# A change to a kernel

A Trainium2 kernel in raw Bass. Each change is traced through the code before it is run; then its result is given, and at the end why.

## The inputs

From the reference program:

~~~python
kernel_name = 'mk_seq_postln_d4_jaxref_r8_6eb67b'
~~~

The reference program's inputs, by name, type and shape:

~~~text
L0_attn_x: float32 [16, 256, 128]
L0_attn_Wq: float32 [128, 128]
L0_attn_bq: float32 [128]
L0_attn_Wk: float32 [128, 128]
L0_attn_bk: float32 [128]
L0_attn_Wv: float32 [128, 128]
L0_attn_bv: float32 [128]
L0_attn_Wo: float32 [128, 128]
L0_attn_bo: float32 [128]
L0_ffn_router_w: float32 [128, 8]
L0_ffn_w1: float32 [8, 128, 512]
L0_ffn_b1: float32 [8, 512]
L0_ffn_w2: float32 [8, 512, 128]
L0_ffn_b2: float32 [8, 128]
L1_attn_W: float32 [384, 128]
L1_attn_b: float32 [384]
L1_ffn_W_r: float32 [128, 128]
L1_ffn_W_k: float32 [128, 128]
L1_ffn_W_v: float32 [128, 128]
L1_ffn_mu_r: float32 [128]
L1_ffn_mu_k: float32 [128]
L2_attn_Wq: float32 [128, 128]
L2_attn_Wk: float32 [128, 128]
L2_attn_Wv: float32 [128, 128]
L2_attn_Wo: float32 [128, 128]
L2_ffn_W_r: float32 [128, 128]
L2_ffn_W_k: float32 [128, 128]
L2_ffn_W_v: float32 [128, 128]
L2_ffn_mu_r: float32 [128]
L2_ffn_mu_k: float32 [128]
L3_attn_W_q: float32 [128, 64]
L3_attn_W_k: float32 [128, 64]
L3_attn_W_v: float32 [128, 64]
L3_attn_W_o: float32 [64, 128]
L3_ffn_gate_w: float32 [16, 128]
L3_ffn_w1: float32 [16, 128, 512]
L3_ffn_w2: float32 [16, 512, 128]
~~~

## The kernel

This version passes the check below. Parts that the changes do not touch are left out, as marked.

~~~python
from contextlib import ExitStack
import numpy as np
import concourse.bass as bass
from concourse import mybir
P = 128
D = 128
SEQS = 16
S = 256
TILES = SEQS * S // P
HEADS = 16
DH = D // HEADS
SLOTS = 4
# ... lines 13 to 34 left out
    def __init__(self, n, slot, least, turn):
        self.n, self.slot, self.least, self.turn = n, slot, least, turn
    def back(self, k):
        return self.n - (k if isinstance(self.n, int) else min(k, self.least))
def sweep(eng, lags, step, n=SEQS, lead=0):
    def peeled(s):
        step(lambda k: Seq(s - k, (s - k) % SLOTS, s - k, (s - k) // SLOTS) if 0 <= s - k < n else None)
    first = lags - 1 + lead
    full = n - first
    for s in range(first):
        peeled(s)
    with eng.Fori(0, full // SLOTS) as i:
        for c in range(SLOTS):
            s0 = first + c
            step(lambda k: Seq(SLOTS * i + (s0 - k), (s0 - k) % SLOTS, s0 - k,
                               i + (s0 - k) // SLOTS))
    for s in range(first + full // SLOTS * SLOTS, n + lags - 1):
        peeled(s)
def wait(eng, sem, n):
    if isinstance(n, int) and n <= 0:
        return
    eng.wait_ge(sem, n)
def wait_apart(eng, sem, n, passed):
    wait(eng, sem, n)
    eng.sem_inc(passed, 1)
def post_norm_stack(nc, x, mats, cols, rows, router0, pack0,
                    w_l3, wo_l3, gate, pack3, out):
    with ExitStack() as ctx:
        def sb(name, shape, dt=F32, at=ctx):
            return at.enter_context(nc.sbuf_tensor(name, shape, dt))
        def sem(name):
            return ctx.enter_context(nc.semaphore(name))
        xg = sb("xg", [P, TILES, D])
        wm = sb("wm", [P, len(MATS), D])
        cv = sb("cv", [P, len(COLS)])
        row1 = sb("row1", [1, len(ROWS) * D])
        rowb = sb("rowb", [P, len(ROWS), D])
        ident = sb("ident", [P, P])
        ident16 = sb("ident16", [P, P], BF16)
        ones = sb("ones", [P, P])
        upto = sb("upto", [P, 2, P])
        hide_k = sb("hide_k", [P, P], BF16)
        hide_q = sb("hide_q", [P, P], BF16)
        half = sb("half", [P, 2])
        omu = sb("omu", [P, 4])
        xs = [sb(f"xs{i}", [P, 2, D]) for i in range(SLOTS)]
        xt = [sb(f"xt{i}", [P, 1 + S]) for i in range(SLOTS)]
        res = [sb(f"res{i}", [P, 2, D]) for i in range(SLOTS)]
        st = [sb(f"st{i}", [P, 2, 6]) for i in range(SLOTS)]
        mv = [sb(f"mv{i}", [P, 2, 2]) for i in range(SLOTS)]
        ve = [sb(f"ve{i}", [P, 2, 1]) for i in range(SLOTS)]
        rstd = [sb(f"rstd{i}", [P, 2, 1]) for i in range(SLOTS)]
        zero_col = sb("zero_col", [P, 1])
        EM = max(E0, E3)
        NG = GROUPS0 + 1
        LD = 64
        rw0 = sb("rw0", [P, E0])
        rw3 = sb("rw3", [P, E3])
        wl = sb("wl", [P, 3, LD])
        wo = sb("wo", [P, D])
        iota_e = sb("iota_e", [P, EM])
        iota_g = sb("iota_g", [P, NG])
        base0 = sb("base0", [P, 2, E0])
        base3 = sb("base3", [P, 2, E3])
        dump = sb("dump", [P, TILES])
# ... lines 100 to 109 stand in the diff
            parts = [sb(f"parts{i}", [P, 3, 2, S], BF16, mem) for i in range(2)]
            mx = [sb(f"mx{i}", [P, 2, HEADS], F32, mem) for i in range(2)]
            mr = [sb(f"mr{i}", [P, 2, HEADS], F32, mem) for i in range(2)]
            mp = [sb(f"mp{i}", [P, 2, 3, HEADS], BF16, mem) for i in range(2)]
            mt = [sb(f"mt{i}", [96, P], BF16, mem) for i in range(2)]
            ob = sb("ob", [P, 4, S], F32, mem)
            rc = [sb(f"rc{i}", [P, 2, HEADS], F32, mem) for i in range(2)]
            on = [sb(f"on{i}", [P, 2, D], F32, mem) for i in range(2)]
            ont = [sb(f"ont{i}", [P, S], F32, mem) for i in range(2)]
            xb = [sb(f"xb{i}", [P, 2, D], F32, mem) for i in range(SLOTS)]
        scr = nc.dram_tensor("scr", (SLOTS, 3, 2, P, S), BF16).ap()
        def psum(name, shape, dt=F32):
            return ctx.enter_context(nc.psum_tensor(name, shape, dt))
        p0 = psum("p0", [P, 512])
        p1 = psum("p1", [P, 512])
        pt = psum("pt", [P, 2, 512])
        pm = psum("pm", [P, 2, 512])
        po = psum("po", [P, 2, 512])
        passed = sem("passed")
        consts = sem("consts")
        consts_v = sem("consts_v")
        w_in = sem("w_in")
        x_in = sem("x_in")
        rows_ps = sem("rows_ps")
        rows_sb = sem("rows_sb")
        x_loaded = [sem(f"x_loaded{i}") for i in range(SLOTS)]
        xt_ps = sem("xt_ps")
        xt_sb = sem("xt_sb")
        res_sb = sem("res_sb")
        ln_st = sem("ln_st")
        ln_mv = sem("ln_mv")
        ln_ve = sem("ln_ve")
        ln_rs = sem("ln_rs")
        ln_x = sem("ln_x")
        out_done = sem("out_done")
        qk_ps = sem("qk_ps")
        v_ps = sem("v_ps")
        qk_sb = sem("qk_sb")
        v_sb = sem("v_sb")
        part1 = sem("part1")
        rest1 = sem("rest1")
        part2 = sem("part2")
        part3 = sem("part3")
        to_scr = sem("to_scr")
        stacked = [sem(f"stacked{i}") for i in range(SLOTS)]
        ms_ps = sem("ms_ps")
        ms_max = sem("ms_max")
        m_parts = sem("m_parts")
        mt_ps = sem("mt_ps")
        mt_sb = sem("mt_sb")
        mrows = [sem(f"mrows{i}") for i in range(SLOTS)]
        ts_ps = sem("ts_ps")
        e_sb = sem("e_sb")
        pv_ps = sem("pv_ps")
        o_sb = sem("o_sb")
        ot_ps = sem("ot_ps")
        o_rc = sem("o_rc")
        o_rc2 = sem("o_rc2")
        o_nrm = sem("o_nrm")
        ont_ps = sem("ont_ps")
        ont_sb = sem("ont_sb")
        y_ps = sem("y_ps")
        xb_sb = sem("xb_sb")
# ... lines 173 to 178 stand in the diff
        def col(name):
            return cv[:, COLS.index(name):COLS.index(name) + 1]
        def row(name):
            return rowb[:, ROWS.index(name), :]
        def load_x(sp, q, done, normed):
            sp.wait_ge(ln_x, 2 * normed) if normed else sp.wait_ge(x_in, 16)
            wait_apart(sp, xt_ps, done + q.back(3), passed)
            sp.dma_start(xs[q.slot][:, :, :], xg[:, bass.ds(2 * q.n, 2), :]).then_inc(x_loaded[q.slot], 16)
        def transpose_x(pe, q, done):
            pe.wait_ge(x_loaded[q.slot], 16 * (done // SLOTS + q.turn + 1))
            pe.transpose(p0[:, 0:P], xs[q.slot][:, 0, :], ident[:, :])
            pe.transpose(p0[:, P:S], xs[q.slot][:, 1, :], ident[:, :]).then_inc(xt_ps, 1)
        def copy_xt(act, q, done):
            act.wait_ge(xt_ps, done + q.n + 1)
            nc.scalar.copy(xt[q.slot][:, 1:1 + S], p0[:, 0:S]).then_inc(xt_sb, 1)
        def norm_stats(dve, q, done):
            dve.wait_ge(res_sb, done + q.n + 1)
            for t in range(2):
                nc.vector.bn_stats(st[q.slot][:, t, :], res[q.slot][:, t, :]).then_inc(ln_st, 1)
            for t in range(2):
                wait_apart(dve, ln_st, 2 * (done + q.n) + 1 + t, passed)
                nc.vector.bn_aggr(mv[q.slot][:, t, :], st[q.slot][:, t, :]).then_inc(ln_mv, 1)
        def norm_rstd(pool, q, done):
            wait_apart(pool, ln_mv, 2 * (done + q.n + 1), passed)
            nc.gpsimd.tensor_scalar(ve[q.slot][:, :, :], mv[q.slot][:, :, 1:2], EPS, None,
                                    ALU.add).then_inc(ln_ve, 1)
            pool.wait_ge(ln_ve, done + q.n + 1)
            nc.gpsimd.tensor_tensor(rstd[q.slot][:, :, :], ve[q.slot][:, :, :],
                                    half[:, :].unsqueeze(2), ALU.pow).then_inc(ln_rs, 1)
        def norm_apply(dve, q, done):
            dve.wait_ge(ln_rs, done + q.n + 1)
            for t in range(2):
                nc.vector.tensor_scalar(xg[:, bass.ds(2 * q.n + t, 1), :], res[q.slot][:, t:t + 1, :],
                                        mv[q.slot][:, t, 0:1], rstd[q.slot][:, t, :],
                                        ALU.subtract, ALU.mult).then_inc(ln_x, 1)
        T0 = 3
        V0 = T0 + 1
        def heads_sync(sp, a, g, n):
            def step(at):
                if (q := at(0)):
                    load_x(sp, q, g, n)
# ... lines 220 to 233 stand in the diff
                        src = scr[q.slot, 3 - n_rows // DH, 1].rearrange("(d h) k -> d (h k)", h=HEADS)
                        sp.dma_start(ks[q.slot][first:first + n_rows, :, :].rearrange("r h k -> r (h k)"),
                                     src.unsqueeze(0).to_broadcast([n_rows // DH, DH, HEADS * S])
                                     ).then_inc(stacked[q.slot], 16)
            sweep(sp, 6, step)
        def heads_tensor(pe, a, g, causal, layer):
            def scores_t(q, j, u):
                b, kt = j // 2, j % 2
                pe.wait_ge(stacked[q.slot], SPLITS * (a // SLOTS + q.turn + 1))
                pe.wait_ge(mrows[q.slot], 32 * (a // SLOTS + q.turn + 1))
                wait(pe, e_sb, 16 * (a + q.n) + 2 * j + u - 1)
                for i in (2 * u, 2 * u + 1):
                    h = 4 * b + i
                    dst = pt[:, i // 2, (i % 2) * S:(i % 2) * S + S]
                    lhs = ks[q.slot][:, h, kt * P:kt * P + P]
                    rhs = qs[q.slot][:, h, :]
                    if not causal:
                        last = pe.matmul(dst, lhs, rhs, start=True, stop=True)
                        continue
                    d0 = kt * P
                    pe.matmul(dst[:, d0:d0 + P], ident16[:, :], hide_k[:, :], start=True, stop=False)
                    last = pe.matmul(dst[:, d0:d0 + P], lhs, rhs[:, d0:d0 + P], start=False, stop=True)
                    if kt == 0:
                        last = pe.matmul(dst[:, P:S], lhs, rhs[:, P:S], start=True, stop=True)
                last.then_inc(ts_ps, 1)
            def scores_m(q, j, u):
                b, qt = j // 2, j % 2
                if j == 0:
                    pe.wait_ge(stacked[q.slot], SPLITS * (a // SLOTS + q.turn + 1))
                wait(pe, ms_max, 16 * (a + q.n) + 2 * j + u - 1)
# ... lines 264 to 271 stand in the diff
                    d0 = qt * P
                    if qt == 1:
                        pe.matmul(dst[:, 0:P], lhs, rhs[:, 0:P], start=True, stop=True)
                    pe.matmul(dst[:, d0:d0 + P], ident16[:, :], hide_q[:, :], start=True, stop=False)
                    last = pe.matmul(dst[:, d0:d0 + P], lhs, rhs[:, d0:d0 + P], start=False, stop=True)
                last.then_inc(ms_ps, 1)
            def times_v(q, j):
                b, kt = j // 2, j % 2
                pe.wait_ge(e_sb, 16 * (a + q.n) + 2 * j + 2)
                pe.wait_ge(v_sb, 2 * (a + q.n + 1))
                if j == 0:
                    wait(pe, o_sb, a + q.n)
                lo = kt * P if causal else 0
                for i in range(4):
                    c0 = (b % 2) * S
                    last = pe.matmul(po[32 * i:32 * i + 32, b // 2, c0 + lo:c0 + S],
                                     va[q.slot][:, kt, 4 * b + i, :], ex[j % 2][:, i, lo:S],
                                     start=(kt == 0), stop=(kt == 1))
                last.then_inc(pv_ps, 1)
            def between(at, j, u):
                if (j, u) == (0, 0) and (q := at(0)):
                    wait(pe, v_sb, 2 * (a + q.n))
                    wait(pe, ont_sb, a + q.back(3))
                    transpose_x(pe, q, g)
                if (j, u) == (0, 1) and (q := at(2)):
                    wait(pe, res_sb, n_of(layer) + q.back(1))
                    if at(1):
                        pe.wait_ge(qk_sb, 2 * (a + at(1).n + 1))
                    wait_apart(pe, m_parts, 4 * (a + q.n + 1), passed)
                    pe.transpose(p1[0:96, :].bitcast(BF16)[:, 0:P],
                                 mp[q.slot % 2][:, :, :, :].rearrange("p t c h -> p (t c h)"),
                                 ident16[:, :]).then_inc(mt_ps, 1)
                if j == 1 and (q := at(0)):
                    xq = xt[q.slot][:, 1:1 + S]
                    if u == 0:
                        pe.wait_ge(xt_sb, g + q.n + 1)
                        if at(2):
                            pe.wait_ge(mt_sb, a + at(2).n + 1)
                        else:
                            wait(pe, qk_sb, 2 * (a + q.n))
                        wait(pe, res_sb, n_of(layer) + q.back(3))
                        pe.matmul(p1[:, 0:S], mat(f"q{layer}"), xq, start=True, stop=True)
                    else:
                        pe.matmul(p1[:, S:2 * S], mat(f"k{layer}"), xq, start=True, stop=True).then_inc(qk_ps, 1)
                if (j, u) == (2, 0) and (q := at(0)):
                    for t in range(2):
                        last = pe.matmul(p0[:, t * P:t * P + P], xt[q.slot][:, 1 + t * P:1 + t * P + P],
                                         mat(f"v{layer}"), start=True, stop=True)
                    last.then_inc(v_ps, 1)
                if j == 5 and (q := at(3)):
                    if u == 0:
                        pe.wait_ge(o_sb, a + q.n + 1)
                        if at(4):
                            pe.wait_ge(res_sb, n_of(layer) + at(4).n + 1)
                        if at(0):
                            pe.wait_ge(v_sb, 2 * (a + at(0).n + 1))
                            pe.wait_ge(qk_sb, 2 * (a + at(0).n + 1))
                    for b in range(4):
                        last = pe.transpose((p0, p1)[u][:, b * P:b * P + P], ob[:, b, u * P:u * P + P], ident[:, :])
                    if u == 1:
                        last.then_inc(ot_ps, 1)
                if (j, u) == (6, 1) and (q := at(3)):
                    pe.wait_ge(o_nrm, 2 * (a + q.n + 1))
                    for t in range(2):
                        last = pe.transpose(p0[:, t * P:t * P + P], on[q.slot % 2][:, t, :], ident[:, :])
                    last.then_inc(ont_ps, 1)
# ... lines 338 to 356 left out
        def heads_scalar(act, a, g, causal):
# ... lines 358 to 365 left out
            def step(at):
                for j in range(8):
# ... lines 368 to 376 left out
                    if j == 0 and (q := at(2)):
                        act.wait_ge(mt_ps, a + q.n + 1)
                        wait(act, ts_ps, 16 * (a + q.back(1)))
                        nc.scalar.copy(mt[q.slot % 2][:, :], p1[0:96, :].bitcast(BF16)[:, 0:P]).then_inc(mt_sb, 1)
# ... lines 381 to 392 left out
        def heads_vector(dve, a, n, causal, layer):
            def row_max(q, j):
                b, qt = j // 2, j % 2
                if j == 0:
                    wait(dve, m_parts, 4 * (a + q.back(1)))
                hi = P if causal and qt == 0 else S
                for u in range(2):
                    dve.wait_ge(ms_ps, 16 * (a + q.n) + 2 * j + u + 1)
                    nc.vector.tensor_reduce(mx[q.slot % 2][:, qt, 4 * b + 2 * u:4 * b + 2 * u + 2],
                                            pm[:, u, :].rearrange("p (b k) -> p b k", k=S)[:, :, 0:hi],
                                            AX.X, ALU.max).then_inc(ms_max, 1)
            def step(at):
                for j in range(8):
# ... lines 406 to 412 left out
                            dve.wait_ge(xb_sb, q.n + 1)
                            nc.vector.tensor_tensor(res[q.slot][:, :, :], y, xb[q.slot][:, :, :],
                                                    ALU.add).then_inc(res_sb, 1)
                        else:
                            nc.vector.tensor_tensor(res[q.slot][:, :, :], y,
                                                    xg[:, bass.ds(2 * q.n, 2), :], ALU.add).then_inc(res_sb, 1)
                        norm_stats(dve, q, n)
                    if j == 1 and (q := at(0)):
                        dve.wait_ge(qk_ps, a + q.n + 1)
                        wait(dve, part3, a + q.back(1))
                        c = float(DH) ** -0.5
                        if layer == 0:
                            nc.vector.tensor_scalar(qk[q.slot % 2][:, 0, :], p1[:, 0:S], col("bq0"), c,
                                                    ALU.add, ALU.mult).then_inc(qk_sb, 1)
                            nc.vector.tensor_scalar(qk[q.slot % 2][:, 1, :], p1[:, S:2 * S], col("bk0"), None,
                                                    ALU.add).then_inc(qk_sb, 1)
                        else:
                            nc.vector.tensor_scalar(qk[q.slot % 2][:, 0, :], p1[:, 0:S], c, None,
                                                    ALU.mult).then_inc(qk_sb, 1)
                            nc.vector.tensor_copy(qk[q.slot % 2][:, 1, :], p1[:, S:2 * S]).then_inc(qk_sb, 1)
                    if j == 2 and (q := at(0)):
                        dve.wait_ge(v_ps, a + q.n + 1)
                        for t in range(2):
                            v = p0[:, t * P:t * P + P].rearrange("p (h d) -> p h d", h=HEADS)
                            dst = va[q.slot][:, t, :, 0:DH]
                            if layer == 0:
                                nc.vector.tensor_tensor(dst, v, row("bv0").rearrange("p (h d) -> p h d", h=HEADS),
                                                        ALU.add).then_inc(v_sb, 1)
                            else:
                                nc.vector.tensor_copy(dst, v).then_inc(v_sb, 1)
                    if j == 2 and (q := at(4)):
                        norm_apply(dve, q, n)
                    if j == 5 and (q := at(3)):
                        dve.wait_ge(ot_ps, a + q.n + 1)
                        for t, bank in ((0, p0), (1, p1)):
                            o = bank[:, :].rearrange("p (h d) -> p h d", d=32)
                            r = rc[q.slot % 2][:, t, :]
                            if layer == 2:
                                nc.vector.tensor_scalar(r.unsqueeze(2), o[:, :, DH:DH + 1], 1e-12, None,
                                                        ALU.max).then_inc(o_rc, 1)
                                dve.wait_ge(o_rc, 2 * q.n + t + 1)
                                nc.vector.reciprocal(r, r).then_inc(o_rc2, 1)
                            else:
                                nc.vector.reciprocal(r.unsqueeze(2), o[:, :, DH:DH + 1]).then_inc(o_rc2, 1)
                        for t, bank in ((0, p0), (1, p1)):
                            dve.wait_ge(o_rc2, 2 * (a + q.n) + t + 1)
                            o = bank[:, :].rearrange("p (h d) -> p h d", d=32)
                            nc.vector.tensor_tensor(on[q.slot % 2][:, t, :].rearrange("p (h d) -> p h d", h=HEADS),
                                                    o[:, :, 0:DH],
                                                    rc[q.slot % 2][:, t, :].unsqueeze(2).to_broadcast([P, HEADS, DH]),
                                                    ALU.mult).then_inc(o_nrm, 1)
                if (q := at(1)):
                    s = q.slot % 2
                    k = 4 * (a + q.n)
                    dve.wait_ge(ms_max, 16 * (a + q.n + 1))
                    wait(dve, mt_ps, a + q.back(1))
                    nc.vector.tensor_scalar(mp[s][:, :, 0, :], mx[s][:, :, :], -1.0, None,
                                            ALU.mult).then_inc(m_parts, 1)
                    dve.wait_ge(m_parts, k + 1)
                    nc.vector.scalar_tensor_tensor(mr[s][:, :, :], mx[s][:, :, :], -1.0, mp[s][:, :, 0, :],
                                                   ALU.mult, ALU.subtract).then_inc(m_parts, 1)
                    dve.wait_ge(m_parts, k + 2)
                    nc.vector.tensor_copy(mp[s][:, :, 1, :], mr[s][:, :, :]).then_inc(m_parts, 1)
                    dve.wait_ge(m_parts, k + 3)
                    nc.vector.tensor_tensor(mp[s][:, :, 2, :], mr[s][:, :, :], mp[s][:, :, 1, :],
# ... lines 478 to 483 stand in the diff
                if (q := at(0)):
                    s = q.slot % 2
                    pool.wait_ge(part1, a + q.n + 1)
                    nc.gpsimd.tensor_tensor(rem[s][:, :, :], qk[s][:, :, :], parts[s][:, 0, :, :],
                                            ALU.subtract).then_inc(rest1, 1)
                    pool.wait_ge(part2, a + q.n + 1)
                    nc.gpsimd.tensor_tensor(parts[s][:, 2, :, :], rem[s][:, :, :], parts[s][:, 1, :, :],
                                            ALU.subtract).then_inc(part3, 1)
                if layer == 0 and (q := at(3)):
                    pool.wait_ge(x_in, 16)
                    pool.wait_ge(rows_sb, len(ROWS))
                    wait(pool, res_sb, q.back(3))
                    for t in range(2):
                        ins = nc.gpsimd.tensor_tensor(xb[q.slot][:, t:t + 1, :], xg[:, bass.ds(2 * q.n + t, 1), :],
                                                      row("bo0").unsqueeze(1), ALU.add)
                    ins.then_inc(xb_sb, 1)
            sweep(pool, 5, step)
        pt0, pt1, pm0, pm1, po0, po1 = (b[:, i, :] for b in (pt, pm, po) for i in range(2))
        with ExitStack() as mem:
            kq = [sb(f"kq{i}", [P, 2, S], F32, mem) for i in range(2)]
            v1 = [sb(f"v1_{i}", [P, 2, D], F32, mem) for i in range(2)]
            vn = [sb(f"vn{i}", [P, 2, D], F32, mem) for i in range(2)]
            e1 = [sb(f"e1_{i}", [P, 2, S], F32, mem) for i in range(2)]
            m1 = [sb(f"m1_{i}", [P, 2], F32, mem) for i in range(2)]
            nb1 = [sb(f"nb1_{i}", [P, 2], F32, mem) for i in range(2)]
            sum1 = [sb(f"sum1_{i}", [P, 2], F32, mem) for i in range(2)]
            inv1 = [sb(f"inv1_{i}", [P, 2], F32, mem) for i in range(2)]
        kq_ps, kq_sb, v1_ps, v1_sb = sem("kq_ps"), sem("kq_sb"), sem("v1_ps"), sem("v1_sb")
        s1_ps, s1_max, s1_nb, e1_sb = sem("s1_ps"), sem("s1_max"), sem("s1_nb"), sem("e1_sb")
        inv1_sb, vn_sb, y1_ps = sem("inv1_sb"), sem("vn_sb"), sem("y1_ps")
        def single_tensor(pe, g, n):
            def step(at):
                if (q := at(1)):
                    s = q.slot % 2
                    pe.wait_ge(kq_sb, 2 * (q.n + 1))
                    wait(pe, e1_sb, 2 * q.n)
                    for t in range(2):
                        last = pe.matmul(pt1[:, t * S:t * S + S], kq[s][:, 1, t * P:t * P + P], kq[s][:, 0, :],
                                         start=True, stop=True)
                    last.then_inc(s1_ps, 1)
                if (q := at(0)):
                    wait(pe, xt_sb, g + q.n)
                    transpose_x(pe, q, g)
                if (q := at(2)):
                    s = q.slot % 2
                    pe.wait_ge(vn_sb, 2 * (q.n + 1))
                    wait(pe, res_sb, n + q.n)
                    for i in range(2):
                        for t in range(2):
                            last = pe.matmul(po0[:, i * P:i * P + P], e1[s][:, t, i * P:i * P + P],
                                             vn[s][:, t, :], start=(t == 0), stop=(t == 1))
                    last.then_inc(y1_ps, 1)
                if (q := at(0)):
                    pe.wait_ge(xt_sb, g + q.n + 1)
                    wait(pe, kq_sb, 2 * q.n)
                    xq = xt[q.slot][:, 1:1 + S]
                    pe.matmul(p1[:, 0:S], mat("q1"), xq, start=True, stop=True)
                    pe.matmul(p1[:, S:2 * S], mat("k1"), xq, start=True, stop=True).then_inc(kq_ps, 1)
                    wait(pe, v1_sb, q.n)
                    for t in range(2):
                        last = pe.matmul(pt0[:, t * P:t * P + P], xq[:, t * P:t * P + P], mat("v1"),
                                         start=True, stop=True)
                    last.then_inc(v1_ps, 1)
            sweep(pe, 4, step)
        def single_scalar(act, g):
# ... lines 549 to 841 left out
        seen = [sb(f"seen{i}", [P, EM], BF16) for i in range(SLOTS)]
# ... lines 843 to 1182 left out
                                                None, ALU.add).then_inc(yt_sb, 1)
                    else:
                        nc.vector.tensor_copy(yt[q.slot % 2][:, 0:T], po0[:, 0:T]).then_inc(yt_sb, 1)
                if (q := at(3)):
                    dve.wait_ge(ye_ps, a + q.n + 1)
                    wait(dve, grp_out[q.slot], 16 * (a // SLOTS + q.turn))
                    nc.vector.tensor_copy(ye[q.slot][0:m, 0:k, :],
                                          po1[0:m, 0:k * D].rearrange("p (t d) -> p t d", t=k)).then_inc(ye_sb, 1)
            sweep(dve, 4, step, n)
        at_row = [sb(f"at_row{i}", [P, 2, 2], U32) for i in range(SLOTS)]
        wrow = [sb(f"wrow{i}", [P, 2, 2]) for i in range(SLOTS)]
        yr = [sb(f"yr{i}", [P, 2, 2, D]) for i in range(SLOTS)]
        part = [sb(f"part{i}", [P, 2, D]) for i in range(2)]
        row_at, wrow_sb, part_sb = (sem(s) for s in ("row_at", "wrow_sb", "part_sb"))
        gathered = [sem(f"gathered{i}") for i in range(SLOTS)]
        def gather_pool(pool, a, n, choices, rows, outs_done, got):
            for s in grp_out:
                pool.wait_ge(s, outs_done // SLOTS)
            def step(at):
                if (q := at(3)):
                    norm_rstd(pool, q, n)
                if (q := at(1)):
                    pool.wait_ge(row_at, a + q.n + 1)
                    wait_apart(pool, res_sb, n + q.back(3), passed)
                    for t in range(2):
                        for i in range(choices):
                            pool.indirect_dma_start(
                                out=yr[q.slot][:, t, i, :], out_offset=None, in_=rows,
                                in_offset=bass.IndirectOffsetOnAxis(ap=at_row[q.slot][:, t, i:i + 1], axis=0)
                            ).then_inc(gathered[q.slot], 16)
            sweep(pool, 5, step)
        def gather_vector(dve, a, n, choices, got):
            def step(at):
                if (q := at(4)):
                    norm_apply(dve, q, n)
                if (q := at(0)):
                    wait(dve, gathered[q.slot], got // SLOTS + 32 * choices * q.turn)
                    nc.vector.tensor_copy(at_row[q.slot][:, :, 0:choices],
                                          places[:, bass.ds(2 * q.n, 2), 0:choices]).then_inc(row_at, 1)
                    nc.vector.tensor_copy(wrow[q.slot][:, :, 0:choices],
                                          weight[:, bass.ds(2 * q.n, 2), 0:choices]).then_inc(wrow_sb, 1)
                if (q := at(2)):
                    dve.wait_ge(wrow_sb, a + q.n + 1)
                    dve.wait_ge(gathered[q.slot], got // SLOTS + 32 * choices * (q.turn + 1))
                    src = xg[:, bass.ds(2 * q.n, 2), :]
                    if choices == 2:
                        for t in range(2):
                            nc.vector.scalar_tensor_tensor(part[q.slot % 2][:, t:t + 1, :], yr[q.slot][:, t, 0:1, :],
                                                           wrow[q.slot][:, t, 0:1], src[:, t:t + 1, :],
                                                           ALU.mult, ALU.add).then_inc(part_sb, 1)
                        dve.wait_ge(part_sb, 2 * (q.n + 1))
                        src = part[q.slot % 2][:, :, :]
                    for t in range(2):
                        last = nc.vector.scalar_tensor_tensor(res[q.slot][:, t:t + 1, :],
                                                              yr[q.slot][:, t, choices - 1:choices, :],
                                                              wrow[q.slot][:, t, choices - 1:choices],
                                                              src[:, t:t + 1, :], ALU.mult, ALU.add)
                    last.then_inc(res_sb, 1)
                    norm_stats(dve, q, n)
            sweep(dve, 5, step)
        def store_out(sp, n):
            def step(at):
                if (q := at(4)):
                    sp.wait_ge(ln_x, 2 * (n + q.n + 1))
                    sp.dma_start(out[bass.ds(2 * q.n, 2)].rearrange("t p d -> p t d"),
                                 xg[:, bass.ds(2 * q.n, 2), :]).then_inc(out_done, 16)
# ... lines 1249 to 1255 stand in the diff
            sp.dma_start(xg[:, :, :], x.rearrange("t p d -> p t d")).then_inc(x_in, 16)
            sp.dma_start(wm[:, :, :], mats.rearrange("p (m d) -> p m d", d=D)).then_inc(w_in, 16)
            sp.dma_start(cv[:, :], cols).then_inc(w_in, 16)
            sp.dma_start(row1[:, :], rows).then_inc(w_in, 16)
            sp.dma_start(rw0[:, :], router0).then_inc(w_in, 16)
            sp.dma_start(rw3[:, :], gate).then_inc(w_in, 16)
            sp.dma_start(wl[:, :, :], w_l3.rearrange("p (m d) -> p m d", d=LD)).then_inc(w_in, 16)
            for t in range(2):
                sp.dma_start(wo[t * LD:t * LD + LD, :], wo_l3).then_inc(w_in, 16)
            sp.wait_ge(consts, CONSTS)
            sp.dma_start(xs3[0:E3 * CAP3, :].rearrange("n d -> (n d)").rearrange("(e p k) -> p e k", p=P, e=E3),
                         zt[:, :].unsqueeze(1).to_broadcast([P, E3, CAP3])).then_inc(zeroed, 16)
            sp.dma_start(xs0[E0 * ROOM0:E0 * ROOM0 + 8 * S, :].rearrange("(e p r) d -> p e (r d)", p=P, e=8),
                         zt[:, 0:2 * D].unsqueeze(1).to_broadcast([P, 8, 2 * D])).then_inc(zeroed, 16)
            heads_sync(sp, 0, 0, 0)
            load_x_routed(sp, N, N, 0, 64)
            list_sync(sp)
            experts_sync(sp, 0, True)
            load_x_only(sp, 4, 2 * N, 2 * N)
            load_x_only(sp, 4, 3 * N, 3 * N)
            heads_sync(sp, N, 4 * N, 4 * N)
            load_x_only(sp, 4, 5 * N, 5 * N)
            load_x_only(sp, 4, 6 * N, 6 * N)
            load_x_routed(sp, 7 * N, 7 * N, 64 * N, 32)
            experts_sync(sp, NG, False)
            store_out(sp, 7 * N)
        @block.tensor
        def _(pe):
            pe.wait_ge(w_in, W_IN)
            pe.wait_ge(consts, CONSTS)
            pe.wait_ge(consts_v, CONSTS_V)
            pe.matmul(po0[:, 0:3 * D], ones[0:1, :], row1[:, :], start=True, stop=True).then_inc(rows_ps, 1)
            pe.wait_ge(rows_sb, len(ROWS))
            heads_tensor(pe, 0, 0, False, 0)
            route_tensor(pe, 0, N, E0, rw0)
            list_tensor(pe)
            experts_tensor(pe, 0, S, NG)
            single_tensor(pe, 2 * N, 2 * N)
            mixing_tensor(pe, 0, 3 * N, 1)
            heads_tensor(pe, N, 4 * N, True, 2)
            mixing_tensor(pe, N, 5 * N, 2)
            linear_tensor(pe, 6 * N, 6 * N)
            route_tensor(pe, N, 7 * N, E3, rw3)
            experts_tensor(pe, NG, CAP3, E3)
        @block.scalar
        def _(act):
            heads_scalar(act, 0, 0, False)
            route_scalar(act, 0, N, E0)
            experts_scalar(act, 0, S, NG, True)
            single_scalar(act, 2 * N)
            mixing_scalar(act, 0, 3 * N)
            heads_scalar(act, N, 4 * N, True)
            mixing_scalar(act, N, 5 * N)
            linear_scalar(act, 6 * N)
            route_scalar(act, N, 7 * N, E3)
            experts_scalar(act, NG, CAP3, E3, False)
        @block.vector
        def _(dve):
            for i in range(SLOTS):
# ... lines 1315 to 1320 stand in the diff
            dve.wait_ge(rows_ps, 1)
            for i in range(len(ROWS)):
                nc.vector.tensor_copy(rowb[:, i, :], po0[:, i * D:i * D + D]).then_inc(rows_sb, 1)
            dve.wait_ge(rows_sb, len(ROWS))
            dve.wait_ge(consts_v, CONSTS_V)
            dve.wait_ge(x_in, 16)
            heads_vector(dve, 0, 0, False, 0)
            route_vector(dve, 0, E0, 2, base0)
            list_vector(dve)
            experts_vector(dve, 0, S, NG, True)
            gather_vector(dve, 0, N, 2, 0)
            single_vector(dve, 2 * N)
            mixing_vector(dve, 0, 3 * N, 3 * N, 1)
            heads_vector(dve, N, 4 * N, True, 2)
            mixing_vector(dve, N, 5 * N, 5 * N, 2)
            linear_vector(dve, 6 * N)
            dve.wait_ge(wt_sb, 5 * N)
            route_vector(dve, N, E3, 1, base3)
            experts_vector(dve, NG, CAP3, E3, False)
            gather_vector(dve, N, 7 * N, 1, 64 * N)
        @block.gpsimd
        def _(pool):
            g = nc.gpsimd
            for t, v in ((ident, 0.0), (ones, 1.0), (upto, 1.0), (hide_k, 0.0), (hide_q, 0.0), (half, -0.5),
# ... lines 1345 to 1351 stand in the diff
                                pattern=[[-1, P]], channel_multiplier=1).then_inc(consts, 1)
            for t in (upto[:, 0, :], upto16[:, :]):
                g.affine_select(out=t, in_=t, compare_op=ALU.is_ge, fill=0.0, base=0,
                                pattern=[[1, P]], channel_multiplier=-1).then_inc(consts, 1)
            g.affine_select(out=hide_k[:, :], in_=hide_k[:, :], compare_op=ALU.is_ge, fill=HIDE, base=0,
                            pattern=[[1, P]], channel_multiplier=-1).then_inc(consts, 1)
            g.affine_select(out=hide_q[:, :], in_=hide_q[:, :], compare_op=ALU.is_ge, fill=HIDE, base=0,
                            pattern=[[-1, P]], channel_multiplier=1).then_inc(consts, 1)
            ig = {"allow_small_or_imprecise_dtypes": True}
            g.iota(iota_e[:, :], [[1, EM]], base=0, channel_multiplier=0, **ig).then_inc(consts, 1)
            g.iota(iota_g[:, :], [[1, NG]], base=0, channel_multiplier=0, **ig).then_inc(consts, 1)
            g.iota(dump[:, :], [[P, TILES]], base=DUMP, channel_multiplier=1, **ig).then_inc(consts, 1)
            g.iota(base0[:, :, :], [[0, 2], [ROOM0, E0]], base=-1, channel_multiplier=0, **ig).then_inc(consts, 1)
            g.iota(base3[:, :, :], [[0, 2], [CAP3, E3]], base=-1, channel_multiplier=0, **ig).then_inc(consts, 1)
            heads_pool(pool, 0, 0, 0)
            route_pool(pool, 0, 2, xs0)
            gather_pool(pool, 0, N, 2, ys0, 16 * NG, 0)
            norm_pool(pool, 2 * N, 4, 2)
            mixing_pool(pool, 0, 3 * N)
            heads_pool(pool, N, 4 * N, 2)
            mixing_pool(pool, N, 5 * N)
            norm_pool(pool, 6 * N, 4, 2)
            route_pool(pool, N, 1, xs3)
            gather_pool(pool, N, 7 * N, 1, ys3, 16 * (NG + E3), 64 * N)
_INS = ["x", "mats", "cols", "rows", "router0", "pack0", "w_l3", "wo_l3", "gate", "pack3"]
def kernel(**inputs):
    import numpy as _np
    import concourse.bacc as _bacc
    from concourse import mybir as _mybir
    from concourse.bass_utils import run_bass_kernel_spmd as _run
    a = {k: _np.asarray(v) for k, v in inputs.items()}
    def turned(w):
        return w.T
    def by_dim(w):
        return w.reshape(HEADS, DH, D).transpose(1, 0, 2).reshape(D, D).T
    def col_by_dim(b):
        return b.reshape(HEADS, DH).T.reshape(D)
    def by_chunk(w):
        return w.reshape(-1, FC, P, D).transpose(0, 2, 1, 3).reshape(-1, P, FC * D)
    w1 = a["L1_attn_W"]
    b1 = a["L1_attn_b"]
    mats = [by_dim(a["L0_attn_Wq"]), by_dim(a["L0_attn_Wk"]), turned(a["L0_attn_Wv"]), turned(a["L0_attn_Wo"]),
            turned(w1[0:D]), turned(w1[D:2 * D]), turned(w1[2 * D:3 * D]),
            turned(a["L1_ffn_W_r"]), turned(a["L1_ffn_W_k"]), turned(a["L1_ffn_W_v"]),
            by_dim(a["L2_attn_Wq"]), by_dim(a["L2_attn_Wk"]), turned(a["L2_attn_Wv"]), turned(a["L2_attn_Wo"]),
            turned(a["L2_ffn_W_r"]), turned(a["L2_ffn_W_k"]), turned(a["L2_ffn_W_v"])]
    cols = [col_by_dim(a["L0_attn_bq"]), col_by_dim(a["L0_attn_bk"]), b1[0:D], b1[D:2 * D],
            a["L1_ffn_mu_r"], a["L1_ffn_mu_k"], a["L2_ffn_mu_r"], a["L2_ffn_mu_k"]]
    laid = {
        "x": a["L0_attn_x"].reshape(TILES, P, D),
        "mats": _np.concatenate(mats, axis=1),
        "cols": _np.stack(cols, axis=1),
        "rows": _np.concatenate([a["L0_attn_bv"], a["L0_attn_bo"], b1[2 * D:3 * D]]).reshape(1, 3 * D),
        "router0": a["L0_ffn_router_w"],
        "pack0": _np.concatenate([a["L0_ffn_w1"], by_chunk(a["L0_ffn_w2"]),
                                  a["L0_ffn_b1"].reshape(E0, FC, P).transpose(0, 2, 1),
                                  a["L0_ffn_b2"].reshape(E0, D, 1)], axis=2),
        "w_l3": _np.concatenate([a["L3_attn_W_q"], a["L3_attn_W_k"], a["L3_attn_W_v"]], axis=1),
        "wo_l3": a["L3_attn_W_o"],
        "gate": a["L3_ffn_gate_w"].T,
        "pack3": _np.concatenate([a["L3_ffn_w1"], by_chunk(a["L3_ffn_w2"])], axis=2),
    }
    nc = _bacc.Bacc("TRN2", target_bir_lowering=False, num_devices=1)
    arrays, args = {}, []
    for name in _INS:
        v = _np.ascontiguousarray(laid[name])
        arrays[f"in_{name}"] = v
# ... lines 1419 to 1423 left out
~~~

## The check

Each version is built for the chip and then run in the instruction-level simulator with its race detector on. The run must end, and the outputs must be finite and agree with the reference within bounds. A version can fail by a data race, a semaphore race, a deadlock, NaN or inf, wrong values, a read of memory that it has not written, or a refusal by the build. The simulator fills memory that was never written with NaN and refuses most reads of bytes that still belong to an earlier tile. The race detector takes semaphore waits and drains, with what follows from them, as order. Queue order serves between TensorE's matmuls and transposes, except in the row-tile case below; on another engine it does not order a compute instruction's write after an earlier compute instruction's read, whatever the distance. It also counts as data races, when nothing orders them, two engines on one PSUM bank and 32-partition quadrant, reads included; two matmuls from different row tiles of one tiling mode into one bank and quadrant; and two Pool instructions in which different Q7 cores both read or both write the same 16 partitions, the cores being counted from each operand's start partition. A wait on an engine's compute instruction covers its earlier compute instructions. Most reads of SBUF or PSUM bytes last written under another tensor's name are refused, padding included.

## Change 1, to the kernel above

~~~diff
--- before.py
+++ after.py
@@ -100,10 +100,11 @@
         upto16 = sb("upto16", [P, P], BF16)
         ones16 = sb("ones16", [P, P], BF16)
         zt = sb("zt", [P, CAP3])
-        ks = [sb(f"ks{i}", [51, HEADS, S], BF16) for i in range(SLOTS)]
+        STACK, MAX_AT = 48, 96
+        ks = [sb(f"ks{i}", [MAX_AT + 3, HEADS, S], BF16) for i in range(SLOTS)]
         va = [sb(f"va{i}", [P, 2, HEADS, 32]) for i in range(SLOTS)]
         with ExitStack() as mem:
-            qs = [sb(f"qs{i}", [51, HEADS, S], BF16, mem) for i in range(SLOTS)]
+            qs = [sb(f"qs{i}", [MAX_AT + 3, HEADS, S], BF16, mem) for i in range(SLOTS)]
             ex = [sb(f"ex{i}", [P, 4, S], F32, mem) for i in range(2)]
             qk = [sb(f"qk{i}", [P, 2, S], F32, mem) for i in range(2)]
             rem = [sb(f"rem{i}", [P, 2, S], F32, mem) for i in range(2)]
@@ -173,6 +174,7 @@
         W_IN = 16 * 8
         CONSTS = 11
         cleared = sem("cleared")
+        qs_zero = sem("qs_zero")
         SPLITS = 16 * 6
         def mat(name):
             return wm[:, MATS.index(name), :]
@@ -220,14 +222,15 @@
                 if (q := at(3)):
                     sp.wait_ge(mt_sb, a + q.n + 1)
                     for t in range(2):
-                        sp.dma_start(qs[q.slot][48:51, :, t * P:t * P + P],
-                                     mt[q.slot % 2][48 * t:48 * t + 48, :]).then_inc(mrows[q.slot], 16)
+                        sp.dma_start(qs[q.slot][MAX_AT:MAX_AT + 3, :, t * P:t * P + P],
+                                     mt[q.slot % 2][STACK * t:STACK * t + STACK, :]).then_inc(mrows[q.slot], 16)
                 if (q := at(1)):
                     sp.wait_ge(part3, a + q.n + 1)
                     sp.dma_start(scr[q.slot].rearrange("t i p k -> p (t i) k"),
                                  parts[q.slot % 2][:, :, :, :].rearrange("p t i k -> p (t i) k")).then_inc(to_scr, 16)
                     wait_apart(sp, to_scr, 16 * (a + q.n + 1), passed)
                     wait_apart(sp, ts_ps, 16 * (a + q.back(3)), passed)
+                    sp.wait_ge(qs_zero, SLOTS * (1 if a == 0 else 2))
                     for first, n_rows in ((0, 24), (24, 16), (40, 8)):
                         src = scr[q.slot, 0:n_rows // DH, 0].rearrange("t (d h) k -> t d (h k)", h=HEADS)
                         sp.dma_start(qs[q.slot][first:first + n_rows, :, :].rearrange("r h k -> r (h k)"), src).then_inc(stacked[q.slot], 16)
@@ -264,8 +267,8 @@
                 for i in (2 * u, 2 * u + 1):
                     h = 4 * b + i
                     dst = pm[:, i // 2, (i % 2) * S:(i % 2) * S + S]
-                    lhs = qs[q.slot][0:48, h, qt * P:qt * P + P]
-                    rhs = ks[q.slot][0:48, h, :]
+                    lhs = qs[q.slot][0:MAX_AT, h, qt * P:qt * P + P]
+                    rhs = ks[q.slot][0:MAX_AT, h, :]
                     if not causal:
                         last = pe.matmul(dst, lhs, rhs, start=True, stop=True)
                         continue
@@ -478,6 +481,8 @@
                                             ALU.subtract).then_inc(m_parts, 1)
             sweep(dve, 5, step)
         def heads_pool(pool, a, n, layer):
+            for i in range(SLOTS):
+                nc.gpsimd.memset(qs[i][0:MAX_AT, :, :], 0.0).then_inc(qs_zero, 1)
             def step(at):
                 if (q := at(4)):
                     norm_rstd(pool, q, n)
@@ -1249,7 +1254,7 @@
             sweep(sp, 5, step)
             sp.wait_ge(out_done, 16 * SEQS)
         N = SEQS
-        CONSTS_V = 3 * SLOTS + 1
+        CONSTS_V = 4 * SLOTS + 1
         block = ctx.enter_context(nc.Block())
         @block.sync
         def _(sp):
@@ -1315,6 +1320,7 @@
                 nc.vector.memset(va[i][:, :, :, DH:DH + 1], 1.0).then_inc(consts_v, 1)
                 nc.vector.memset(va[i][:, :, :, DH + 1:], 0.0).then_inc(consts_v, 1)
                 nc.vector.memset(xt[i][:, 0:1], 0.0).then_inc(consts_v, 1)
+                nc.vector.memset(ks[i][MAX_AT:MAX_AT + 3, :, :], 1.0).then_inc(consts_v, 1)
             dve.wait_ge(w_in, W_IN)
             nc.vector.tensor_scalar(omu[:, :], cv[:, COLS.index("mr1"):COLS.index("mr1") + 4], -1.0, 1.0,
                                     ALU.mult, ALU.add).then_inc(consts_v, 1)
@@ -1345,7 +1351,7 @@
                          (zt, 0.0), (zero_col, 0.0), (ones16, 1.0), (upto16, 1.0), (ident16, 0.0)):
                 g.memset(t[tuple([slice(None)] * len(t.shape))], v).then_inc(cleared, 1)
             for i in range(SLOTS):
-                g.memset(ks[i][:, :, :], 1.0).then_inc(cleared, 1)
+                g.memset(ks[i][0:MAX_AT, :, :], 0.0).then_inc(cleared, 1)
             pool.wait_ge(cleared, 11 + SLOTS)
             for t in (ident, ident16):
                 g.affine_select(out=t[:, :], in_=t[:, :], compare_op=ALU.not_equal, fill=1.0, base=0,
~~~

### Trace

1. Hunks in order, no judgement.
 - Allocation: `STACK, MAX_AT = 48, 96`; `ks` and `qs` go from 51 to `MAX_AT + 3` = 99 partitions; the free shape [HEADS, S] bf16 is unchanged.
 - Semaphores: a new one, `qs_zero`.
 - `heads_sync`: the max rows go to `qs[96:99]` instead of `qs[48:51]`; the `mt` slice is spelled with STACK; a wait on `qs_zero` of 4 or 8 stands before the stack DMAs.
 - `scores_m`: both operands read 0:96 instead of 0:48.
 - `heads_pool`: four Pool memsets of `qs[i][0:96]` to 0, each incrementing `qs_zero`, run on each call.
 - `CONSTS_V`: 3*SLOTS+1 becomes 4*SLOTS+1.
 - Vector prologue: memset of `ks[i][96:99]` to 1.0, incrementing `consts_v`.
 - Pool prologue: the `ks` memset becomes 0:96 with 0.0 instead of the whole tensor with 1.0.

2. Space. A slot of `ks` or `qs` takes 16*256*2 = 8192 bytes per partition before and after. Only the partition count grows, from 51 to 99, which is below 128. Offsets along the partition do not move, so there is no growth.

3. Arithmetic of `scores_t`. It reads `lhs = ks[q.slot][:, h, ...]` and `rhs = qs[q.slot][:, h, :]`, now K = 99. Rows 0..47 hold the stacked parts: the loop `((0, 24), (24, 16), (40, 8))` ends at 48. Rows 48..95 are zero on both sides. Rows 96..98 are 1.0 in `ks` and the three negated-max parts in `qs`. The sum is the old 51-row sum plus 48 zero products. `scores_m` reads 0:96, which is the old 48 rows plus 48 zero rows, and leaves out the max rows as before. The values agree, provided every padding row is really zero when read.

4. Who writes `ks` rows 48..95? `g.memset(ks[i][0:MAX_AT, :, :], 0.0).then_inc(cleared, 1)`. Pool then waits `cleared` at 11 + SLOTS = 15, that is 11 constant memsets and 4 of `ks`; the count is unchanged. Only after that do the affine selects increment `consts`. SP waits `consts` at CONSTS before any stack DMA, so the zeroing cannot land over stacked data in rows 0..47. PE waits `consts` before its heads. `ks` is allocated on `ctx`, so it is not overlaid, and one clearing serves layer 2 too; the stack DMAs never touch rows 48..95.

5. Who writes `ks` rows 96..98? VectorE, `nc.vector.memset(ks[i][MAX_AT:MAX_AT + 3, :, :], 1.0).then_inc(consts_v, 1)`. Per slot there are now four increments, so 16, plus one for `omu` gives 17 = 4*4+1. PE's `pe.wait_ge(consts_v, CONSTS_V)` therefore needs all of them, and so does the Vector wait. Can it hang? The `omu` operation needs only `w_in`, which SP loads unconditionally, so 17 is reached. Could the Vector and Pool memsets collide? The ranges 96..98 and 0..95 are disjoint. The operand starts at partition 96 with 3 partitions, the start of the last quadrant, in SBUF and bf16; nothing illegal shows.

6. `qs` in layer 0. Pool writes 0:96 at the start of `heads_pool`, incrementing `qs_zero` to 4. SP at `at(1)` does `sp.wait_ge(qs_zero, SLOTS * (1 if a == 0 else 2))`, which is 4, then issues the DMAs into rows 0..47. Does any DMA into `qs` escape the wait? The max-row DMA goes to 96..98, outside the memset. PE reads 0:96 after `stacked[q.slot]` reaches 96*(turn+1), and those DMAs were issued after the wait, so the zeros are covered. For sequence 0 this is slot 0 at 96; for sequence 8, slot 0, turn 2, it is 288; for sequence 15, slot 3, turn 3, it is 384. The wait of 4 on every trip stays satisfied. Rows 96..98 are read only by `scores_t`, which also waits `mrows` at 32*(turn+1), two DMAs of 16.

7. Max-row shapes. `qs[96:99, :, t*128:...]` is 3*16*128 elements, and `mt[48t:48t+48, :]` is 48*128. These match, in the order (c h) as before. WAR on a slot is still governed by `wait_apart(sp, ts_ps, 16 * (a + q.back(3)), passed)` for the stack rows; the max rows keep their old issue position and waits, only the partitions move.

8. `qs` in layer 2, the suspicious part. `qs` sits in `mem`, whose bytes are handed to later tensors (`kq`, `e1` and others). The second batch of memsets runs right after `mixing_pool(pool, 0, 3 * N)` with no wait of its own. Could it overwrite bytes an earlier layer still uses? The stack DMAs used to be held back by `load_x` waiting on `ln_x`; the memset is not. The body of `mixing_pool` is left out. What is printed: `norm_rstd` is Pool's share of every layer's norm, and begins `wait_apart(pool, ln_mv, 2 * (done + q.n + 1), passed)`. For the last mixing sequence, with done = 48 and n = 15, that is 128. `bn_aggr` reaches 128 only after `bn_stats` on the final `res`.

9. That final `res` depends on the last matmuls and activations of the layer, and a wait on a Vector instruction covers Vector's earlier ones. Work still open then is `norm_apply`, touching `xg`, `res`, `mv` and `rstd`, all on `ctx`. Only Pool's own reads in the unseen body remain, and their results would feed the same chain. Nothing printed shows an open access to the overlaid bytes.

10. Deadlock through the second wait of 8? SP in layer 2 waits for Pool's second batch; Pool gets there after `mixing_pool`, which needs only layer 1 work already issued by SP. There is no cycle. Semaphore race? All increments are Pool's, and the fifth comes three layers after the last wait for 4, so the fourth increment alone meets that wait.

11. The bytes are renamed in between. In layer 2 rows 0..95 are rewritten under the name `qs` by the memset, and rows 96..98 by the `mrows` DMAs, all before PE reads. No read of another tensor's bytes arises.

12. Pool neighbours. The four memsets touch distinct tensors and all start at partition 0, so a core always serves the same partitions. The next Pool operations write `ve`, `rem` and `parts`. No Q7 overlap appears. The Trainium skill notes that cores are not synchronised, but no Pool instruction reads `qs`.

13. TensorE rows. K = 96 and 99 both start at partition 0 and span beyond 64 rows, like the K = 128 `hide` matmuls of the same group, so accumulation in one bank gains no second row tile. The start and stop flags are unchanged.

14. Weighing. No certain fault appears. The riskiest access is the layer 2 memset of overlaid `qs`; the `ln_mv` wait inside the last `norm_rstd` closes it as far as printed lines show, leaving a small risk of a data race. The forecast is a pass.

Verdict before the run: it passes the check (chance of passing: 83 in 100).

### Result

The version passed the check.

## Why change 1 passed

A near version failed with a data race:

~~~text
RaceCondition: Serialization hazard (Pool instruction with Q7 core 6 writing SBUF partitions 96-111 then Pool instruction with Q7 core 0 writing SBUF partitions 96-111): the earlier instruction is Pool instruction #15 and engine Pool is only synchronized with Pool instructions through #4 when the current instruction issues; two Q7 cores both reading, or both writing, the same 16 SBUF partitions at the same time can corrupt data and hang the Pool engine (seen on trn2 hardware). Make the Pool engine wait for the earlier instruction's completion before it issues the current one.
Earlier instruction:
[cut]
~~~

From that version to this one:

~~~diff
--- before.py
+++ after.py
@@ -1255,5 +1255,5 @@
             sp.wait_ge(out_done, 16 * SEQS)
         N = SEQS
-        CONSTS_V = 3 * SLOTS + 1
+        CONSTS_V = 4 * SLOTS + 1
         block = ctx.enter_context(nc.Block())
         @block.sync
@@ -1321,4 +1321,5 @@
                 nc.vector.memset(va[i][:, :, :, DH + 1:], 0.0).then_inc(consts_v, 1)
                 nc.vector.memset(xt[i][:, 0:1], 0.0).then_inc(consts_v, 1)
+                nc.vector.memset(ks[i][MAX_AT:MAX_AT + 3, :, :], 1.0).then_inc(consts_v, 1)
             dve.wait_ge(w_in, W_IN)
             nc.vector.tensor_scalar(omu[:, :], cv[:, COLS.index("mr1"):COLS.index("mr1") + 4], -1.0, 1.0,
@@ -1352,6 +1353,5 @@
             for i in range(SLOTS):
                 g.memset(ks[i][0:MAX_AT, :, :], 0.0).then_inc(cleared, 1)
-                g.memset(ks[i][MAX_AT:MAX_AT + 3, :, :], 1.0).then_inc(cleared, 1)
-            pool.wait_ge(cleared, 11 + 2 * SLOTS)
+            pool.wait_ge(cleared, 11 + SLOTS)
             for t in (ident, ident16):
                 g.affine_select(out=t[:, :], in_=t[:, :], compare_op=ALU.not_equal, fill=1.0, base=0,
~~~

The place that could most easily have broken is the split of `ks` between its two fill values. Rows 96..98 need 1.0 and rows 48..95 get 0.0; rows 0..47 are cleared too but are then overwritten by the stack DMAs.

In the near version both fills ran on Pool. `g.memset(ks[i][0:MAX_AT, :, :], 0.0)` starts at partition 0 and stops at 95, so it does not reach core 6; core 6 writes partitions 96-111 only in a taller operand that starts at partition 0, such as a 128-partition constant. `g.memset(ks[i][MAX_AT:MAX_AT + 3, :, :], 1.0)` starts at partition 96, so its first core, core 0, writes that same group. The message names exactly that pair, core 6 then core 0 on 96-111. The earlier one, Pool instruction #15, is likely a memset reaching that group, such as one of the 128-partition constants; its identity is cut. The only wait came after the whole batch, `pool.wait_ge(cleared, 11 + 2 * SLOTS)`, so nothing separated the two.

The deciding rule, stated by the message and the check, is that two Pool instructions whose different cores both write the same 16 partitions need a completion wait between them. Different tensors do not excuse it.

The passing version keeps it right with `nc.vector.memset(ks[i][MAX_AT:MAX_AT + 3, :, :], 1.0).then_inc(consts_v, 1)`. The remaining Pool memsets start at partition 0. `CONSTS_V = 4 * SLOTS + 1` makes TensorE wait for the moved writes, 16 + 1 = 17.

On a chip. No chip run of this version is shown, and a pass in the simulator leaves that open.

The trace in hindsight. The forecast was right. Step 5 decided it, placing the 1.0 rows on VectorE and counting 17 increments, and step 12 closed the Pool side by noting that the new memsets "all start at partition 0". Step 12's reason "touch distinct tensors" would not have protected against this hazard: the hazard concerns partitions, and the near version's message arises between Pool writes to 96-111.

One step is false. Step 10 says "the fifth comes three layers after the last wait for 4"; the second `heads_pool` is layer 2, two layers after layer 0.

Steps 8 and 9 rested partly on the left-out body of `mixing_pool`. The pass settles for the simulator that the second batch of `qs` memsets raises no race over the overlaid bytes.

To carry over. When a Pool memset is split so that one part starts at a partition other than 0, recount the Q7 cores from each operand's start and look for a completion wait between it and neighbouring Pool writes to the same 16 partitions, even of other tensors.
